# A change to a kernel

A Trainium2 kernel in raw Bass. Each change is traced through the code before it is run; then its result is given, and at the end why.

## The reference

~~~python
import numpy as np
import jax
import jax.numpy as jnp
def _softmax(x, axis=-1):
    return jax.nn.softmax(x, axis=axis)
def _gelu(x):
    return jax.nn.gelu(x, approximate=True)
def _silu(x):
    return jax.nn.silu(x)
def _sigmoid(x):
    return jax.nn.sigmoid(x)
def _layernorm(x, axis=-1, eps=1e-05):
    m = jnp.mean(x, axis=axis, keepdims=True)
    v = jnp.var(x, axis=axis, keepdims=True)
    return (x - m) / jnp.sqrt(v + eps)
def _scatter_add(tgt, idx, src, axis=0):
    return tgt.at[idx].add(src)
def _segment_sum(src, seg, n):
    return jax.ops.segment_sum(src, seg, n)
kernel_name = 'mk_sandwich_d1_jaxref_r2_b83cda'
def setup_inputs(seed: int=0):
    np.random.seed(seed)
    _w = jnp.asarray
    def _L0_attn_setup():
        import jax, jax.numpy as jnp
        import numpy as np
        B, T, D = (2, 1024, 512)
        H = 16
        DH = D // H
        EPS = 1e-06
        def _feature_map(x):
            return jax.nn.elu(x) + 1.0
        key = jax.random.key(seed)
        ks = jax.random.split(key, 9)
        s = 0.02
        return {'x': jax.random.normal(ks[0], (B, T, D), dtype=jnp.float32), 'Wq': jax.random.normal(ks[1], (D, D), dtype=jnp.float32) * s, 'bq': jnp.zeros((D,), dtype=jnp.float32), 'Wk': jax.random.normal(ks[2], (D, D), dtype=jnp.float32) * s, 'bk': jnp.zeros((D,), dtype=jnp.float32), 'Wv': jax.random.normal(ks[3], (D, D), dtype=jnp.float32) * s, 'bv': jnp.zeros((D,), dtype=jnp.float32), 'Wo': jax.random.normal(ks[4], (D, D), dtype=jnp.float32) * s, 'bo': jnp.zeros((D,), dtype=jnp.float32)}
    _L0_attn_in = _L0_attn_setup()
    def _L0_ffn_setup():
        import jax, jax.numpy as jnp
        import numpy as np
        BLOCK_SIZE = 32
        FP6_E2M3_MAX = 7.5
        def _build_fp6_e2m3_grid():
            vals = set()
            for bits in range(64):
                s = bits >> 5 & 1
                e = bits >> 3 & 3
                m = bits & 7
                v = m / 8.0 if e == 0 else (1.0 + m / 8.0) * 2.0 ** (e - 1)
                vals.add(-v if s else v)
            return np.array(sorted(vals), dtype=np.float32)
        _GRID = jnp.asarray(_build_fp6_e2m3_grid())
        def _nearest_on_grid(x, grid):
            idx = jnp.clip(jnp.searchsorted(grid, x), 0, grid.shape[0] - 1)
            idx_lo = jnp.maximum(idx - 1, 0)
            v_hi = grid[idx]
            v_lo = grid[idx_lo]
            return jnp.where(jnp.abs(x - v_lo) <= jnp.abs(x - v_hi), v_lo, v_hi)
        def _mx_quantize(t, eps=1e-30):
            rows, K = t.shape
            blocks = t.reshape(rows, K // BLOCK_SIZE, BLOCK_SIZE)
            scales = jnp.maximum(jnp.max(jnp.abs(blocks), axis=-1) / FP6_E2M3_MAX, eps)
            q = _nearest_on_grid(blocks / scales[..., None], _GRID)
            return (q, scales)
        key = jax.random.key(seed)
        k1, k2, k3 = jax.random.split(key, 3)
        x = jax.random.normal(k1, (8, 4096, 512), dtype=jnp.float32)
        weight = jax.random.normal(k2, (512, 512), dtype=jnp.float32) * 0.02
        bias = jax.random.normal(k3, (512,), dtype=jnp.float32) * 0.02
        return {'x': x, 'weight': weight, 'bias': bias}
    _L0_ffn_in = _L0_ffn_setup()
    _d = {'L0_attn_x': _L0_attn_in['x'], 'L0_attn_Wq': _L0_attn_in['Wq'], 'L0_attn_bq': _L0_attn_in['bq'], 'L0_attn_Wk': _L0_attn_in['Wk'], 'L0_attn_bk': _L0_attn_in['bk'], 'L0_attn_Wv': _L0_attn_in['Wv'], 'L0_attn_bv': _L0_attn_in['bv'], 'L0_attn_Wo': _L0_attn_in['Wo'], 'L0_attn_bo': _L0_attn_in['bo'], 'L0_ffn_weight': _L0_ffn_in['weight'], 'L0_ffn_bias': _L0_ffn_in['bias']}
    _x0 = _d['L0_attn_x']
    _d['L0_attn_x'] = jax.random.normal(jax.random.fold_in(jax.random.key(seed), 1), (4, 4096, 512), dtype=_x0.dtype)
    del _x0
    return _d
def reference(L0_attn_x, L0_attn_Wq, L0_attn_bq, L0_attn_Wk, L0_attn_bk, L0_attn_Wv, L0_attn_bv, L0_attn_Wo, L0_attn_bo, L0_ffn_weight, L0_ffn_bias):
    def _L0_attn_ref(x, Wq, bq, Wk, bk, Wv, bv, Wo, bo):
        import jax, jax.numpy as jnp
        import numpy as np
        B, T, D = (2, 1024, 512)
        H = 16
        DH = D // H
        EPS = 1e-06
        def _feature_map(x):
            return jax.nn.elu(x) + 1.0
        b, t, d = x.shape
        q = (x @ Wq.T + bq).reshape(b, t, H, DH).transpose(0, 2, 1, 3)
        k = (x @ Wk.T + bk).reshape(b, t, H, DH).transpose(0, 2, 1, 3)
        v = (x @ Wv.T + bv).reshape(b, t, H, DH).transpose(0, 2, 1, 3)
        q = _feature_map(q)
        k = _feature_map(k)
        kv = jnp.einsum('bhtd,bhte->bhtde', k, v)
        kv_cum = jnp.cumsum(kv, axis=2)
        numerator = jnp.einsum('bhtd,bhtde->bhte', q, kv_cum)
        k_cum = jnp.cumsum(k, axis=2)
        denominator = jnp.einsum('bhtd,bhtd->bht', q, k_cum)
        denominator = jnp.maximum(denominator, EPS)[..., None]
        out = numerator / denominator
        out = out.transpose(0, 2, 1, 3).reshape(b, t, d)
        return out @ Wo.T + bo
    def _L0_ffn_ref(x, weight, bias):
        import jax, jax.numpy as jnp
        import numpy as np
        BLOCK_SIZE = 32
        FP6_E2M3_MAX = 7.5
        def _build_fp6_e2m3_grid():
            vals = set()
            for bits in range(64):
                s = bits >> 5 & 1
                e = bits >> 3 & 3
                m = bits & 7
                v = m / 8.0 if e == 0 else (1.0 + m / 8.0) * 2.0 ** (e - 1)
                vals.add(-v if s else v)
            return np.array(sorted(vals), dtype=np.float32)
        _GRID = jnp.asarray(_build_fp6_e2m3_grid())
        def _nearest_on_grid(x, grid):
            idx = jnp.clip(jnp.searchsorted(grid, x), 0, grid.shape[0] - 1)
            idx_lo = jnp.maximum(idx - 1, 0)
            v_hi = grid[idx]
            v_lo = grid[idx_lo]
            return jnp.where(jnp.abs(x - v_lo) <= jnp.abs(x - v_hi), v_lo, v_hi)
        def _mx_quantize(t, eps=1e-30):
            rows, K = t.shape
            blocks = t.reshape(rows, K // BLOCK_SIZE, BLOCK_SIZE)
            scales = jnp.maximum(jnp.max(jnp.abs(blocks), axis=-1) / FP6_E2M3_MAX, eps)
            q = _nearest_on_grid(blocks / scales[..., None], _GRID)
            return (q, scales)
        batch_shape = x.shape[:-1]
        in_features = x.shape[-1]
        x2 = x.astype(jnp.float32).reshape(-1, in_features)
        w2 = weight.astype(jnp.float32)
        xq, xs = _mx_quantize(x2)
        wq, ws = _mx_quantize(w2)
        xd = (xq * xs[..., None]).reshape(x2.shape)
        wd = (wq * ws[..., None]).reshape(w2.shape)
        out = xd @ wd.T + bias
        return out.reshape(*batch_shape, -1)
    x = L0_attn_x
    x = x + _layernorm(_L0_attn_ref(_layernorm(x, axis=-1), L0_attn_Wq, L0_attn_bq, L0_attn_Wk, L0_attn_bk, L0_attn_Wv, L0_attn_bv, L0_attn_Wo, L0_attn_bo), axis=-1)
    x = x + _layernorm(_L0_ffn_ref(_layernorm(x, axis=-1), L0_ffn_weight, L0_ffn_bias), axis=-1)
    return x
_drawn_inputs = setup_inputs
def setup_inputs(seed=0):
    import zlib
    import numpy as np
    out = dict(_drawn_inputs(seed))
    spreads = {'L0_attn_bq': (0.0, 2.0),
     'L0_attn_bk': (0.0, 2.0),
     'L0_attn_bv': (0.0, 0.1),
     'L0_attn_bo': (0.0, 0.1)}
    factors = {'L0_attn_Wq': 22.352, 'L0_attn_Wk': 5.803}
    for name, (base, spread) in spreads.items():
        noise = np.random.default_rng([zlib.crc32(name.encode()), seed]).standard_normal(out[name].shape)
        drawn = base * np.exp(spread * noise) if base else spread * noise
        out[name] = jnp.asarray(drawn.astype(out[name].dtype))
    for name, factor in factors.items():
        out[name] = (out[name] * factor).astype(out[name].dtype)
    return out
~~~

## The kernel

This version passes the check below. Parts that the changes do not touch are left out, as marked.

~~~python
from contextlib import ExitStack
import concourse.bass as bass
from concourse import mybir
F32 = mybir.dt.float32
F32R = mybir.dt.float32r
FP8 = mybir.dt.float8e4
ALU = mybir.AluOpType
ACT = mybir.ActivationFunctionType
AX_X = mybir.AxisListType.X
P = 128
NSEQ, LEN, D = 4, 4096, 512
HEADS, DH = 16, 32
G = D // P
HPG = P // DH
TILES = LEN // P
ROWS = NSEQ * P
BLOCK = 32
NBLK = D // BLOCK
FP6_MAX = 7.5
MX_EPS = 1e-30
DEN_EPS = 1e-6
LN_EPS = 1e-5
FP8_SHIFT = 64.0
WORK0, WORK1, DEN, ATT = range(4)
BANK_ORDER = [
# ... lines 26 to 35 left out
BANK_OF = dict(BANK_ORDER)
STAGES = [stage for stage, _ in BANK_ORDER]
HALVES = 2
HROWS = ROWS // HALVES
SEL_END = (HALVES - 1) * 32 + (G - 1) * HPG
# ... lines 41 to 45 left out
def count(tile, n, per=4):
    return tile * per + n + 1
def build(nc, x, wq, wk, wv, wo, wf, bq, bk, bv, bo, bf, consts, out):
    ctx = ExitStack()
    with ctx:
        def sb(name, shape, dt=F32):
            return ctx.enter_context(nc.sbuf_tensor(name, shape, dt))
        def sem(name):
            return ctx.enter_context(nc.semaphore(name))
        w_hi = {m: sb(f"w{m}_hi", [P, G, D], F32R) for m in "qkvof"}
        w_lo = {m: sb(f"w{m}_lo", [P, G, D], F32R) for m in "qkvof"}
        bias_q = sb("bias_q", [P, G])
        bias_k = sb("bias_k", [P, G])
        minus_bias_q = sb("minus_bias_q", [P, G])
        minus_bias_k = sb("minus_bias_k", [P, G])
        bias_v = sb("bias_v", [P, D])
        bias_o = sb("bias_o", [P, D])
        bias_f = sb("bias_f", [P, D])
        ident = sb("ident", [P, P])
        causal = sb("causal", [P, P])
        den_sel = sb("den_sel", [P, SEL_END + P], F32R)
        bc_sel = sb("bc_sel", [P, G, HALVES, P], F32R)
# ... lines 68 to 72 left out
        exp_t = sb("exp_t", [P, 2, ROWS])
        KT = sb("KT", [P, G, ROWS])
        QT = sb("QT", [P, G, ROWS])
        V = sb("V", [P, NSEQ, D])
        kc = sb("kc", [P, G, ROWS])
        carry = sb("carry", [P, G, NSEQ])
# ... lines 79 to 82 left out
        A = sb("A", [P, HPG, G, P])
        S = sb("S", [P, NSEQ, G, P])
# ... lines 85 to 88 left out
        q8 = sb("q8", [P, NSEQ, D], FP8)
        amax = sb("amax", [P, NSEQ, NBLK])
        xs = sb("xs", [P, NSEQ, NBLK])
        rxs = sb("rxs", [P, NSEQ, NBLK])
        xd = sb("xd", [P, D])
# ... lines 94 to 98 left out
        F_PLACE = [0, 1, 0, 2]
# ... lines 100 to 106 left out
        w_amax = sb("w_amax", [P, G * NBLK])
        work = [ctx.enter_context(nc.psum_tensor(f"work{n}", [P, D], F32)) for n in range(2)]
        den_bank = ctx.enter_context(nc.psum_tensor("den_bank", [P, ROWS], F32))
        att_bank_flat = ctx.enter_context(nc.psum_tensor("att_bank", [P, D], F32))
        att_bank = att_bank_flat[:].rearrange("p (g t) -> p g t", g=G)
        score_bank = [ctx.enter_context(nc.psum_tensor(f"score{j}", [P, G, P], F32)) for j in range(HPG)]
        loaded = sem("loaded")
        x_in_loaded = [sem(f"x_in_loaded{n}") for n in range(2)]
        x_res_loaded = [sem(f"x_res_loaded{n}") for n in range(NSEQ)]
        f_place_free = [sem(f"f_place_free{n}") for n in range(3)]
        half_set = sem("half_set")
        w8_set = sem("w8_set")
        passed = sem("passed")
        set_act = sem("set_act")
        set_dve = sem("set_dve")
        set_pe = sem("set_pe")
        x_tr = sem("x_tr")
        k_mm = sem("k_mm")
        q_mm = sem("q_mm")
# ... lines 126 to 154 left out
        v_set = sem("v_set")
# ... lines 156 to 160 left out
        a_set = sem("a_set")
        oT_set = sem("oT_set")
        s_set = sem("s_set")
# ... lines 164 to 177 left out
        r_set = sem("r_set")
        xd_set = sem("xd_set")
        out_set = sem("out_set")
        STAGE = {"k": KT, "q": QT, "v": V, "o": kc}
        W_DRAM = {"k": wk, "q": wq, "v": wv, "o": wo}
        N_SETUP = 4 + 1 + 2 + 3 + 2 + 2
        freed = {"x": (xT_set, 4), "k": (k_act, 4), "q": (q_act, 4), "v": (v_set, 4), "bc": (qn_set, 4),
                 "kn": (kn_set, 4), "st": (s_set, 4), "o": (o_biased, 4), "xd": (xdT_set, 4),
                 "f": (f_biased, 4), "att": (oT_set, 4), "den": (den_clamped, 1)}
        def wait_apart(engine, semaphore, value):
            engine.wait_ge(semaphore, value)
            engine.sem_inc(passed, 1)
        def bank(stage):
            return [work[0], work[1], den_bank, att_bank_flat][BANK_OF[stage]]
        def had_before(stage, here, before):
            at = STAGES.index(stage)
            for back in range(1, at + len(STAGES) + 1):
                turns, other = (at - back) // len(STAGES), STAGES[(at - back) % len(STAGES)]
                if BANK_OF[other] == BANK_OF[stage] and tile_of(other) in (before if turns else here):
                    return other, turns
            return None
        def product_wait(i, g):
            return (kcq_set[g // 2], count(i, g % 2, 2))
        def low_wait(i, g):
            return (kcq_lo_set[g // 2], count(i, g % 2, 2))
# ... lines 203 to 209 left out
        def _(sp):
            for s in f_place_free:
                sp.sem_inc(s, 16)
            for m in "kqvo":
                sp.dma_start(STAGE[m][:], W_DRAM[m]).then_inc(loaded, 16)
            sp.dma_start(A[:].rearrange("p j g t -> p (j g t)"), wf).then_inc(loaded, 16)
            sp.dma_start(bias_q[:], bq).then_inc(loaded, 16)
            sp.dma_start(bias_k[:], bk).then_inc(loaded, 16)
            for dst, src in ((bias_v, bv), (bias_o, bo), (bias_f, bf)):
                sp.dma_start(dst[:], src.to_broadcast([P, D])).then_inc(loaded, 16)
            sp.dma_start(ident[:], consts[:, 0:P]).then_inc(loaded, 16)
            sp.dma_start(causal[:], consts[:, P:2 * P]).then_inc(loaded, 16)
            sp.dma_start(xd[:, 0:SEL_END + P], consts[:, 2 * P:2 * P + SEL_END + P]).then_inc(loaded, 16)
            sp.dma_start(exp_t[:].rearrange("p u r -> p (u r)"),
                         consts[:, 3 * P + SEL_END:3 * P + SEL_END + HALVES * D]).then_inc(loaded, 16)
            def load_x(tile, b):
                slot = b % 2
                if b >= 2:
                    sp.wait_ge(xn_set, count(tile, b - 2))
                elif not (isinstance(tile, int) and tile == 0):
                    sp.wait_ge(xn_set, count(tile - 1, b + 2))
                sp.dma_start(x_in[:, slot, :], x[b, bass.ts(tile, P), :]).then_inc(x_in_loaded[slot], 16)
            def load_res(tile, b):
                if not (isinstance(tile, int) and tile == 0):
                    sp.wait_ge(out_set, count(tile - 1, b))
                sp.dma_start(x_res[:, b, :], x[b, bass.ts(tile, P), :]).then_inc(x_res_loaded[b], 16)
            def store(tile, b):
                sp.wait_ge(out_set, count(tile, b))
                sp.dma_start(out[b, bass.ts(tile, P), :], f_out[b]).then_inc(f_place_free[F_PLACE[b]], 16)
            def turn(i, prev, cur, nxt):
                if nxt:
                    load_x(i + 1, 0)
                    load_x(i + 1, 1)
                for b in range(NSEQ):
                    if prev:
                        store(i - 1, b)
                    if cur:
                        load_res(i, b)
                    if nxt and b >= 2:
                        load_x(i + 1, b)
            for b in range(NSEQ):
                load_x(0, b)
            turn(0, False, True, True)
            with sp.Fori(1, TILES - 1) as i:
                turn(i, True, True, True)
            turn(TILES - 1, True, True, False)
            turn(TILES, True, False, False)
            for place, s in enumerate(f_place_free):
                sp.wait_ge(s, 16 * (1 + F_PLACE.count(place) * TILES))
        @block.tensor
        def _(pe):
            pe.wait_ge(set_dve, 4)
            for g in range(G):
                if g >= 2:
                    pe.wait_ge(set_dve, 4 + g - 1)
                for c in range(G):
                    last = nc.tensor.transpose(work[g % 2][:, c * P:(c + 1) * P],
                                               A[:, c, g, :], ident[:])
                last.then_inc(set_pe, 1)
            pe.wait_ge(set_dve, 9)
            pe.wait_ge(set_act, 1)
            def take(i, stage, here, before):
                found = had_before(stage, here, before)
                if found is None:
                    return
                other, turns = found
                reader, per = freed[other[0]]
                pe.wait_ge(reader, count(i + turns + tile_of(other), other[1], per))
            def product3(dst, st_hi, st_lo, mv_hi, mv_lo, groups=range(G)):
                for c in groups:
                    nc.tensor.matmul(dst, st_hi(c), mv_hi(c), start=(c == 0), stop=False)
# ... lines 281 to 283 left out
            def by_feature(m, g):
                cols = slice(g * P, (g + 1) * P)
                return product3(bank((m, g))[:], lambda c: w_hi[m][:, c, cols], lambda c: w_lo[m][:, c, cols],
                                lambda c: xT_hi[:, c, :], lambda c: xT_lo[:, c, :])
            def by_row(m, b, hi, lo, cols, groups=range(G)):
                return product3(bank((m, b))[:], lambda c: hi[:, c, cols], lambda c: lo[:, c, cols],
                                lambda c: w_hi[m][:, c, :], lambda c: w_lo[m][:, c, :], groups)
            def transposes(stage, src):
                for g in range(G):
                    last = nc.tensor.transpose(bank(stage)[:, g * P:(g + 1) * P], src(g), ident[:])
                return last
            def turn(i, here, before):
                prev, cur, nxt = -1 in here, 0 in here, 1 in here
                def k(g):
                    if cur:
                        take(i, ("k", g), here, before)
                        if g == 0:
                            pe.wait_ge(xT_set, count(i, 3))
                        by_feature("k", g).then_inc(k_mm, 1)
                def q(g):
                    if cur:
                        take(i, ("q", g), here, before)
                        by_feature("q", g).then_inc(q_mm, 1)
                def v(b, c):
                    if cur:
                        if c == 0:
                            take(i, ("v", b), here, before)
                        last = by_row("v", b, xT_hi, xT_lo, slice(b * P, (b + 1) * P), [c])
                        if c == G - 1:
                            last.then_inc(v_mm, 1)
                def den(g):
                    if cur:
                        if g == 0:
                            take(i, ("den", 0), here, before)
                        pe.wait_ge(*low_wait(i, g))
                        for u in range(HALVES):
                            window = SEL_END - 32 * u - HPG * g
                            sel = den_sel[:, window:window + P]
# ... lines 322 to 324 left out
                            last = nc.tensor.matmul(den_bank[:, 0:HROWS], sel, kcq_lo[:, g % 2, half],
                                                    start=False, stop=(g == G - 1 and u == HALVES - 1))
                        last.then_inc(den_mm, 1)
                def bc(g):
                    if cur:
# ... lines 330 to 336 left out
                def scores(b, g):
                    if cur:
# ... lines 339 to 341 left out
                        for j in range(HPG):
# ... lines 343 to 347 left out
                            if g == G - 1:
                                last.then_inc(score_mm, 1)
                def kn(b):
                    if cur:
                        take(i, ("kn", b), here, before)
                        transposes(("kn", b), lambda g: KT[:, g, b * P:(b + 1) * P]).then_inc(kn_tr, 1)
                def attend(b):
                    if cur:
                        pe.wait_ge(a_set, count(i, b * HPG + HPG - 1, 16))
                        pe.wait_ge(v_set, count(i, b))
                        if not isinstance(i, int) or i > 0:
                            pe.wait_ge(s_set, count(i - 1, b))
                        take(i, ("att", b), here, before)
                        for g in range(G):
                            nc.tensor.matmul(att_bank[:, g, :], S[:, b, g, :], QT[:, g, b * P:(b + 1) * P],
                                             start=True, stop=False, skip_group_check=True)
                            for j in range(HPG):
                                feats = slice((g * HPG + j) * DH, (g * HPG + j + 1) * DH)
                                last = nc.tensor.matmul(att_bank[j * DH:(j + 1) * DH, g, :], V[:, b, feats],
                                                        A[:, j, g, :], start=False, stop=True,
                                                        skip_group_check=True)
                        last.then_inc(att_mm, 1)
                def state(b):
                    if cur:
                        take(i, ("st", b), here, before)
                        pe.wait_ge(kn_set, count(i, b))
                        for g in range(G):
                            for j in range(HPG):
                                feats = slice((g * HPG + j) * DH, (g * HPG + j + 1) * DH)
                                last = nc.tensor.matmul(bank(("st", b))[j * DH:(j + 1) * DH, g * DH:(g + 1) * DH],
                                                        Kn[:, feats], V[:, b, feats], start=True, stop=True)
                        last.then_inc(st_mm, 1)
                def x_transposes(b):
                    if nxt:
                        take(i, ("x", b), here, before)
                        pe.wait_ge(xn_set, count(i + 1, b))
                        transposes(("x", b), lambda g: xn[:, g * P:(g + 1) * P]).then_inc(x_tr, 1)
                def o(tile, b):
                    take(i, ("o", b), here, before)
                    pe.wait_ge(oT_set, count(tile, b))
                    by_row("o", b, oT_hi, oT_lo, slice(0, P)).then_inc(o_mm, 1)
                def xd_transposes(b):
                    if prev:
                        take(i, ("xd", b), here, before)
                        pe.wait_ge(xd_set, count(i - 1, b))
                        transposes(("xd", b), lambda g: xd[:, g * P:(g + 1) * P]).then_inc(xd_tr, 1)
                def f(b):
                    if prev:
                        take(i, ("f", b), here, before)
                        pe.wait_ge(xdT_set, count(i - 1, b))
                        by_row("f", b, xdT_hi[b % 2], xdT_lo[b % 2], slice(0, P)).then_inc(f_mm, 1)
                k(0)
# ... lines 400 to 445 left out
                        o(i, b - 1)
                    attend(b)
                    state(b)
            for b in range(NSEQ):
                found = had_before(("x", b), {1}, set())
                if found:
                    pe.wait_ge(xT_set, count(0, found[0][1]))
                pe.wait_ge(xn_set, count(0, b))
                transposes(("x", b), lambda g: xn[:, g * P:(g + 1) * P]).then_inc(x_tr, 1)
            turn(0, {0, 1}, {1})
            with pe.Fori(1, TILES - 1) as i:
                turn(i, {-1, 0, 1}, {-1, 0, 1})
            turn(TILES - 1, {-1, 0}, {-1, 0, 1})
            turn(TILES, {-1}, {-1, 0})
        @block.scalar
        def _(act):
            act.wait_ge(loaded, 16 * N_SETUP)
            for m in "kqvo":
                nc.scalar.copy(w_hi[m][:], STAGE[m][:])
            nc.scalar.copy(den_sel[:], xd[:, 0:SEL_END + P])
            nc.scalar.copy(bc_sel[:].rearrange("p g u c -> p (g u c)"),
                           exp_t[:].rearrange("p u r -> p (u r)")).then_inc(set_act, 1)
            for g in range(G):
                act.wait_ge(set_pe, g + 1)
                nc.scalar.copy(w_hi["f"][:, g, :], work[g % 2][:]).then_inc(set_act, 1)
            def x_hi(tile, b):
                act.wait_ge(x_tr, count(tile, b))
                nc.scalar.copy(xT_hi[:, :, b * P:(b + 1) * P],
                               bank(("x", b))[:].rearrange("p (g t) -> p g t", g=G)).then_inc(xT_hi_set, 1)
            def norm(tile, n, b, dst, src):
                act.wait_ge(rstd_set[n], count(tile, b))
                return nc.scalar.activation(dst, src, ACT.Identity, bias=shift[n][:, b:b + 1],
                                            scale=rs[n][:, b:b + 1])
            def x_norm(tile, b):
                if b > 0:
                    act.wait_ge(x_tr, count(tile, b - 1))
                elif not (isinstance(tile, int) and tile == 0):
                    act.wait_ge(x_tr, count(tile - 1, 3))
                norm(tile, "x", b, xn[:], x_in[:, b % 2, :]).then_inc(xn_set, 1)
            def feature_map(i, m, g, dst, mm, clamped, done, added):
# ... lines 486 to 491 left out
                nc.scalar.activation(dst[:, g, :], bank((m, g))[:], ACT.Relu, bias=bias[:, g:g + 1]).then_inc(done, 1)
                act.wait_ge(clamped, count(i, g))
                nc.scalar.activation(exp_t[:, g % 2, :], exp_t[:, g % 2, :], ACT.Exp,
                                     scale=-1.0).then_inc(exp_done[m], 1)
            def turn(i, prev, cur, nxt):
                def k(g):
                    if cur:
                        if g >= 2:
                            added = (k_set, count(i, g - 2))
                        elif isinstance(i, int) and i == 0:
                            added = None
                        else:
                            added = (q_set, count(i - 1, g + 2))
                        feature_map(i, "k", g, KT, k_mm, k_clamped, k_act, added)
                def q(g):
                    if cur:
                        added = (q_set, count(i, g - 2)) if g >= 2 else (k_set, count(i, g + 2))
                        feature_map(i, "q", g, QT, q_mm, q_clamped, q_act, added)
# ... lines 510 to 580 left out
            for b in range(NSEQ):
                x_norm(0, b)
                x_hi(0, b)
            turn(0, False, True, True)
            with act.Fori(1, TILES - 1) as i:
                turn(i, True, True, True)
            turn(TILES - 1, True, True, False)
            turn(TILES, True, False, False)
        @block.vector
        def _(dve):
            nc.vector.memset(S[:], 0.0)
            nc.vector.memset(carry[:], 0.0)
            dve.wait_ge(loaded, 16 * N_SETUP)
            nc.vector.tensor_scalar(minus_bias_q[:], bias_q[:], -1.0, None, ALU.mult)
            nc.vector.tensor_scalar(minus_bias_k[:], bias_k[:], -1.0, None, ALU.mult)
            wf_blocks = A[:].rearrange("p j g t -> p (j g t)").rearrange("p (n k) -> p n k", k=BLOCK)
            w8 = q8[:].rearrange("p b d -> p (b d)").rearrange("p (n k) -> p n k", k=BLOCK)
            wide = [P, G * NBLK, BLOCK]
            nc.vector.tensor_reduce(w_amax[:], wf_blocks, AX_X, ALU.max, apply_absolute_value=True).then_inc(set_dve, 1)
            dve.wait_ge(set_dve, 1)
            ws = xs[:].rearrange("p b n -> p (b n)")
            rws = rxs[:].rearrange("p b n -> p (b n)")
            nc.vector.tensor_scalar(ws, w_amax[:], FP8_SHIFT / FP6_MAX, FP8_SHIFT * MX_EPS,
                                    ALU.mult, ALU.max).then_inc(set_dve, 1)
            dve.wait_ge(set_dve, 2)
            nc.vector.reciprocal(rws, ws).then_inc(set_dve, 1)
            dve.wait_ge(set_dve, 3)
            nc.vector.tensor_tensor(w8, wf_blocks, rws.unsqueeze(2).to_broadcast(wide), ALU.mult,
                                    saturate=False).then_inc(w8_set, 1)
            dve.wait_ge(w8_set, 1)
            nc.vector.tensor_tensor(wf_blocks, w8, ws.unsqueeze(2).to_broadcast(wide), ALU.mult).then_inc(set_dve, 1)
            for g in range(G):
                dve.wait_ge(set_act, 2 + g)
                nc.vector.tensor_tensor(w_lo["f"][:, g, :], work[g % 2][:], w_hi["f"][:, g, :].bitcast(F32),
                                        ALU.subtract).then_inc(set_dve, 1)
            for m in "kqvo":
                last = nc.vector.tensor_tensor(w_lo[m][:], STAGE[m][:], w_hi[m][:].bitcast(F32), ALU.subtract)
            last.then_inc(set_dve, 1)
            def stats(tile, n, b, src):
                nc.vector.bn_stats(bn[n][:, b, :], src).then_inc(seen[n], 1)
                wait_apart(dve, seen[n], count(tile, b))
                nc.vector.bn_aggr(mv[n][:, b, :], bn[n][:, b, :]).then_inc(joined[n], 1)
                dve.wait_ge(joined[n], count(tile, b))
                nc.vector.tensor_scalar(ve[n][:, b:b + 1], mv[n][:, b, 1:2], LN_EPS, None,
                                        ALU.add).then_inc(var_set[n], 1)
            def x_stats(tile, b):
                dve.wait_ge(x_in_loaded[b % 2], 16 * count(tile, b // 2, 2))
                stats(tile, "x", b, x_in[:, b % 2, :])
            def x_lo(tile, b):
                dve.wait_ge(xT_hi_set, count(tile, b))
                cols = slice(b * P, (b + 1) * P)
                nc.vector.tensor_tensor(xT_lo[:, :, cols], bank(("x", b))[:].rearrange("p (g t) -> p g t", g=G),
                                        xT_hi[:, :, cols].bitcast(F32), ALU.subtract).then_inc(xT_set, 1)
            def turn(i, prev, cur, nxt):
# ... lines 635 to 639 left out
                def scan(g):
                    if cur:
                        dve.wait_ge(k_set, count(i, g))
                        if isinstance(i, int) and i == 0 and g == 0:
                            dve.wait_ge(set_dve, 9)
                        for b in range(NSEQ):
                            cols = slice(b * P, (b + 1) * P)
                            last = nc.vector.tensor_tensor_scan(kc[:, g, cols], KT[:, g, cols], KT[:, g, cols],
                                                                carry[:, g, b:b + 1], ALU.add, ALU.bypass)
                            last.then_inc(scanned, 1)
                        dve.wait_ge(scanned, count(i, g * NSEQ + 3, 16))
                        nc.vector.tensor_copy(carry[:, g, :], kc[:, g, :].rearrange("p (b t) -> p b t", b=NSEQ)
                                              [:, :, P - 1]).then_inc(kc_set, 1)
# ... lines 653 to 710 left out
                def r_stats(tile, b):
                    dve.wait_ge(r_set, count(tile, b))
                    stats(tile, "r", b, x_res[:, b, :])
# ... lines 714 to 731 left out
                        nc.vector.tensor_tensor(xdT_lo[b % 2], bank(("xd", b))[:].rearrange("p (g t) -> p g t", g=G),
                                                xdT_hi[b % 2].bitcast(F32), ALU.subtract).then_inc(xdT_set, 1)
# ... lines 734 to 800 left out
                        x_stats(i + 1, b + 1)
                    if cur and b >= 1:
                        r_stats(i, b - 1)
            for b in range(NSEQ):
                x_stats(0, b)
                x_lo(0, b)
            turn(0, False, True, True)
            with dve.Fori(1, TILES - 1) as i:
                turn(i, True, True, True)
# ... lines 810 to 812 left out
        def _(pool):
            nc.gpsimd.memset(minus_half[:], -0.5).then_inc(half_set, 1)
            pool.wait_ge(half_set, 1)
            def rstd(tile, n, b):
                pool.wait_ge(var_set[n], count(tile, b))
                nc.gpsimd.tensor_tensor(rs[n][:, b:b + 1], ve[n][:, b:b + 1], minus_half[:],
                                        ALU.pow).then_inc(rs_set[n], 1)
                wait_apart(pool, rs_set[n], count(tile, b))
                nc.gpsimd.tensor_scalar(shift[n][:, b:b + 1], mv[n][:, b, 0:1], rs[n][:, b:b + 1], -1.0,
                                        ALU.mult, ALU.mult).then_inc(rstd_set[n], 1)
            def turn(i, prev, cur, nxt):
                def residual(tile, b):
                    pool.wait_ge(x_res_loaded[b], 16 * count(tile, 0, 1))
                    pool.wait_ge(o_normed, count(tile, b))
                    nc.gpsimd.tensor_tensor(x_res[:, b, :], x_res[:, b, :], o_buf[:, b % 2, :],
                                            ALU.add).then_inc(r_set, 1)
# ... lines 829 to 848 left out
                def output(b):
                    if prev:
                        pool.wait_ge(f_normed, count(i - 1, b))
                        nc.gpsimd.tensor_tensor(f_out[b], f_out[b], x_res[:, b, :],
                                                ALU.add).then_inc(out_set, 1)
# ... lines 854 to 876 left out
                output(2)
                if prev:
                    rstd(i - 1, "f", 3)
                output(3)
                for b in range(1, NSEQ):
                    if nxt:
                        rstd(i + 1, "x", b)
                    if cur and b >= 2:
                        rstd(i, "r", b - 2)
                    if cur:
                        rstd(i, "o", b - 1)
                        residual(i, b - 1)
            for b in range(NSEQ):
                rstd(0, "x", b)
            turn(0, False, True, True)
            with pool.Fori(1, TILES - 1) as i:
                turn(i, True, True, True)
            turn(TILES - 1, True, True, False)
            turn(TILES, True, False, False)
def shape_constants(np):
    ident = np.eye(P, dtype=np.float32)
    causal = np.triu(np.ones((P, P), np.float32))
# ... lines 899 to 907 left out
def kernel(L0_attn_x, L0_attn_Wq, L0_attn_bq, L0_attn_Wk, L0_attn_bk, L0_attn_Wv, L0_attn_bv,
# ... lines 909 to 912 left out
    def input_major(w):
        return np.ascontiguousarray(np.asarray(w).T.reshape(G, P, D).transpose(1, 0, 2))
    def row(v):
        return np.asarray(v).reshape(1, D)
    def by_group(v):
        return np.ascontiguousarray(np.asarray(v).reshape(G, P).T)
# ... lines 919 to 928 left out
    args = [nc.dram_tensor(f"in_{n}", a.shape, F32, kind="ExternalInput").ap() for n, a in arrays.items()]
    out = nc.dram_tensor("out", (NSEQ, LEN, D), F32, kind="ExternalOutput").ap()
# ... lines 931 to 934 left out
~~~

## The check

Each version is built for the chip and then run in the instruction-level simulator with its race detector on. The run must end, and the outputs must be finite and agree with the reference within bounds. A version can fail by a data race, a semaphore race, a deadlock, NaN or inf, wrong values, a read of memory that it has not written, or a refusal by the build. The simulator fills memory that was never written with NaN and refuses most reads of bytes that still belong to an earlier tile.

## Change 1, to the kernel above

~~~diff
--- before.py
+++ after.py
@@ -110,16 +110,24 @@
         att_bank_flat = ctx.enter_context(nc.psum_tensor("att_bank", [P, D], F32))
         att_bank = att_bank_flat[:].rearrange("p (g t) -> p g t", g=G)
         score_bank = [ctx.enter_context(nc.psum_tensor(f"score{j}", [P, G, P], F32)) for j in range(HPG)]
-        loaded = sem("loaded")
+        wf_loaded = sem("wf_loaded")
+        w_loaded = {m: sem(f"w_loaded_{m}") for m in "kqvo"}
+        small_loaded = sem("small_loaded")
         x_in_loaded = [sem(f"x_in_loaded{n}") for n in range(2)]
         x_res_loaded = [sem(f"x_res_loaded{n}") for n in range(NSEQ)]
         f_place_free = [sem(f"f_place_free{n}") for n in range(3)]
         half_set = sem("half_set")
         w8_set = sem("w8_set")
         passed = sem("passed")
-        set_act = sem("set_act")
-        set_dve = sem("set_dve")
-        set_pe = sem("set_pe")
+        w_hi_set = sem("w_hi_set")
+        w_lo_set = sem("w_lo_set")
+        wf_quantised = sem("wf_quantised")
+        wf_tr = sem("wf_tr")
+        wf_hi_set = sem("wf_hi_set")
+        wf_lo_set = sem("wf_lo_set")
+        minus_set = sem("minus_set")
+        sel_set = sem("sel_set")
+        state_zeroed = sem("state_zeroed")
         x_tr = sem("x_tr")
         k_mm = sem("k_mm")
         q_mm = sem("q_mm")
@@ -178,9 +186,10 @@
         r_set = sem("r_set")
         xd_set = sem("xd_set")
         out_set = sem("out_set")
+        wf_bank = [den_bank, att_bank_flat]
         STAGE = {"k": KT, "q": QT, "v": V, "o": kc}
         W_DRAM = {"k": wk, "q": wq, "v": wv, "o": wo}
-        N_SETUP = 4 + 1 + 2 + 3 + 2 + 2
+        N_WF, N_SMALL = 2, 8
         freed = {"x": (xT_set, 4), "k": (k_act, 4), "q": (q_act, 4), "v": (v_set, 4), "bc": (qn_set, 4),
                  "kn": (kn_set, 4), "st": (s_set, 4), "o": (o_biased, 4), "xd": (xdT_set, 4),
                  "f": (f_biased, 4), "att": (oT_set, 4), "den": (den_clamped, 1)}
@@ -210,18 +219,6 @@
         def _(sp):
             for s in f_place_free:
                 sp.sem_inc(s, 16)
-            for m in "kqvo":
-                sp.dma_start(STAGE[m][:], W_DRAM[m]).then_inc(loaded, 16)
-            sp.dma_start(A[:].rearrange("p j g t -> p (j g t)"), wf).then_inc(loaded, 16)
-            sp.dma_start(bias_q[:], bq).then_inc(loaded, 16)
-            sp.dma_start(bias_k[:], bk).then_inc(loaded, 16)
-            for dst, src in ((bias_v, bv), (bias_o, bo), (bias_f, bf)):
-                sp.dma_start(dst[:], src.to_broadcast([P, D])).then_inc(loaded, 16)
-            sp.dma_start(ident[:], consts[:, 0:P]).then_inc(loaded, 16)
-            sp.dma_start(causal[:], consts[:, P:2 * P]).then_inc(loaded, 16)
-            sp.dma_start(xd[:, 0:SEL_END + P], consts[:, 2 * P:2 * P + SEL_END + P]).then_inc(loaded, 16)
-            sp.dma_start(exp_t[:].rearrange("p u r -> p (u r)"),
-                         consts[:, 3 * P + SEL_END:3 * P + SEL_END + HALVES * D]).then_inc(loaded, 16)
             def load_x(tile, b):
                 slot = b % 2
                 if b >= 2:
@@ -247,8 +244,26 @@
                         load_res(i, b)
                     if nxt and b >= 2:
                         load_x(i + 1, b)
-            for b in range(NSEQ):
-                load_x(0, b)
+            def load(dst, src, signal):
+                sp.dma_start(dst, src).then_inc(signal, 16)
+            load_x(0, 0)
+            load_x(0, 1)
+            load(ident[:], consts[:, 0:P], wf_loaded)
+            load(A[:].rearrange("p j g t -> p (j g t)"), wf, wf_loaded)
+            load(STAGE["k"][:], W_DRAM["k"], w_loaded["k"])
+            load(bias_q[:], bq, small_loaded)
+            load(bias_k[:], bk, small_loaded)
+            load_x(0, 2)
+            load_x(0, 3)
+            load(STAGE["q"][:], W_DRAM["q"], w_loaded["q"])
+            load(causal[:], consts[:, P:2 * P], small_loaded)
+            load(xd[:, 0:SEL_END + P], consts[:, 2 * P:3 * P + SEL_END], small_loaded)
+            load(exp_t[:].rearrange("p u r -> p (u r)"),
+                 consts[:, 3 * P + SEL_END:3 * P + SEL_END + HALVES * D], small_loaded)
+            for dst, src in ((bias_v, bv), (bias_o, bo), (bias_f, bf)):
+                load(dst[:], src.to_broadcast([P, D]), small_loaded)
+            load(STAGE["v"][:], W_DRAM["v"], w_loaded["v"])
+            load(STAGE["o"][:], W_DRAM["o"], w_loaded["o"])
             turn(0, False, True, True)
             with sp.Fori(1, TILES - 1) as i:
                 turn(i, True, True, True)
@@ -258,16 +273,6 @@
                 sp.wait_ge(s, 16 * (1 + F_PLACE.count(place) * TILES))
         @block.tensor
         def _(pe):
-            pe.wait_ge(set_dve, 4)
-            for g in range(G):
-                if g >= 2:
-                    pe.wait_ge(set_dve, 4 + g - 1)
-                for c in range(G):
-                    last = nc.tensor.transpose(work[g % 2][:, c * P:(c + 1) * P],
-                                               A[:, c, g, :], ident[:])
-                last.then_inc(set_pe, 1)
-            pe.wait_ge(set_dve, 9)
-            pe.wait_ge(set_act, 1)
             def take(i, stage, here, before):
                 found = had_before(stage, here, before)
                 if found is None:
@@ -292,6 +297,9 @@
                 for g in range(G):
                     last = nc.tensor.transpose(bank(stage)[:, g * P:(g + 1) * P], src(g), ident[:])
                 return last
+            def weights(i, m):
+                if isinstance(i, int) and i == 0:
+                    pe.wait_ge(w_lo_set, 1 + "kqvo".index(m))
             def turn(i, here, before):
                 prev, cur, nxt = -1 in here, 0 in here, 1 in here
                 def k(g):
@@ -299,15 +307,18 @@
                         take(i, ("k", g), here, before)
                         if g == 0:
                             pe.wait_ge(xT_set, count(i, 3))
+                            weights(i, "k")
                         by_feature("k", g).then_inc(k_mm, 1)
                 def q(g):
                     if cur:
                         take(i, ("q", g), here, before)
+                        weights(i, "q")
                         by_feature("q", g).then_inc(q_mm, 1)
                 def v(b, c):
                     if cur:
                         if c == 0:
                             take(i, ("v", b), here, before)
+                            weights(i, "v")
                         last = by_row("v", b, xT_hi, xT_lo, slice(b * P, (b + 1) * P), [c])
                         if c == G - 1:
                             last.then_inc(v_mm, 1)
@@ -315,6 +326,9 @@
                     if cur:
                         if g == 0:
                             take(i, ("den", 0), here, before)
+                            if isinstance(i, int) and i == 0:
+                                pe.wait_ge(sel_set, 1)
+                                pe.wait_ge(wf_lo_set, G)
                         pe.wait_ge(*low_wait(i, g))
                         for u in range(HALVES):
                             window = SEL_END - 32 * u - HPG * g
@@ -353,14 +367,17 @@
                         transposes(("kn", b), lambda g: KT[:, g, b * P:(b + 1) * P]).then_inc(kn_tr, 1)
                 def attend(b):
                     if cur:
+                        take(i, ("att", b), here, before)
+                        if isinstance(i, int) and i == 0:
+                            pe.wait_ge(state_zeroed, 2)
+                        else:
+                            pe.wait_ge(s_set, count(i - 1, b))
+                        for g in range(G):
+                            nc.tensor.matmul(att_bank[:, g, :], S[:, b, g, :], QT[:, g, b * P:(b + 1) * P],
+                                             start=(g == 0), stop=False, skip_group_check=True)
                         pe.wait_ge(a_set, count(i, b * HPG + HPG - 1, 16))
                         pe.wait_ge(v_set, count(i, b))
-                        if not isinstance(i, int) or i > 0:
-                            pe.wait_ge(s_set, count(i - 1, b))
-                        take(i, ("att", b), here, before)
                         for g in range(G):
-                            nc.tensor.matmul(att_bank[:, g, :], S[:, b, g, :], QT[:, g, b * P:(b + 1) * P],
-                                             start=True, stop=False, skip_group_check=True)
                             for j in range(HPG):
                                 feats = slice((g * HPG + j) * DH, (g * HPG + j + 1) * DH)
                                 last = nc.tensor.matmul(att_bank[j * DH:(j + 1) * DH, g, :], V[:, b, feats],
@@ -385,6 +402,7 @@
                 def o(tile, b):
                     take(i, ("o", b), here, before)
                     pe.wait_ge(oT_set, count(tile, b))
+                    weights(i, "o")
                     by_row("o", b, oT_hi, oT_lo, slice(0, P)).then_inc(o_mm, 1)
                 def xd_transposes(b):
                     if prev:
@@ -446,12 +464,20 @@
                         o(i, b - 1)
                     attend(b)
                     state(b)
+            pe.wait_ge(wf_loaded, 16 * N_WF)
             for b in range(NSEQ):
                 found = had_before(("x", b), {1}, set())
                 if found:
                     pe.wait_ge(xT_set, count(0, found[0][1]))
                 pe.wait_ge(xn_set, count(0, b))
                 transposes(("x", b), lambda g: xn[:, g * P:(g + 1) * P]).then_inc(x_tr, 1)
+            pe.wait_ge(wf_quantised, 4)
+            for g in range(G):
+                if g >= 2:
+                    pe.wait_ge(wf_lo_set, g - 1)
+                for c in range(G):
+                    last = nc.tensor.transpose(wf_bank[g % 2][:, c * P:(c + 1) * P], A[:, c, g, :], ident[:])
+                last.then_inc(wf_tr, 1)
             turn(0, {0, 1}, {1})
             with pe.Fori(1, TILES - 1) as i:
                 turn(i, {-1, 0, 1}, {-1, 0, 1})
@@ -459,15 +485,9 @@
             turn(TILES, {-1}, {-1, 0})
         @block.scalar
         def _(act):
-            act.wait_ge(loaded, 16 * N_SETUP)
-            for m in "kqvo":
-                nc.scalar.copy(w_hi[m][:], STAGE[m][:])
-            nc.scalar.copy(den_sel[:], xd[:, 0:SEL_END + P])
-            nc.scalar.copy(bc_sel[:].rearrange("p g u c -> p (g u c)"),
-                           exp_t[:].rearrange("p u r -> p (u r)")).then_inc(set_act, 1)
-            for g in range(G):
-                act.wait_ge(set_pe, g + 1)
-                nc.scalar.copy(w_hi["f"][:, g, :], work[g % 2][:]).then_inc(set_act, 1)
+            def high(m):
+                act.wait_ge(w_loaded[m], 16)
+                nc.scalar.copy(w_hi[m][:], STAGE[m][:]).then_inc(w_hi_set, 1)
             def x_hi(tile, b):
                 act.wait_ge(x_tr, count(tile, b))
                 nc.scalar.copy(xT_hi[:, :, b * P:(b + 1) * P],
@@ -499,7 +519,7 @@
                         if g >= 2:
                             added = (k_set, count(i, g - 2))
                         elif isinstance(i, int) and i == 0:
-                            added = None
+                            added = (sel_set, 1)
                         else:
                             added = (q_set, count(i - 1, g + 2))
                         feature_map(i, "k", g, KT, k_mm, k_clamped, k_act, added)
@@ -581,6 +601,19 @@
             for b in range(NSEQ):
                 x_norm(0, b)
                 x_hi(0, b)
+                if b == 1:
+                    high("k")
+            act.wait_ge(minus_set, 1)
+            for g in range(G):
+                act.wait_ge(wf_tr, g + 1)
+                nc.scalar.copy(w_hi["f"][:, g, :], wf_bank[g % 2][:]).then_inc(wf_hi_set, 1)
+            high("q")
+            act.wait_ge(small_loaded, 16 * N_SMALL)
+            nc.scalar.copy(den_sel[:], xd[:, 0:SEL_END + P])
+            nc.scalar.copy(bc_sel[:].rearrange("p g u c -> p (g u c)"),
+                           exp_t[:].rearrange("p u r -> p (u r)")).then_inc(sel_set, 1)
+            high("v")
+            high("o")
             turn(0, False, True, True)
             with act.Fori(1, TILES - 1) as i:
                 turn(i, True, True, True)
@@ -588,34 +621,30 @@
             turn(TILES, True, False, False)
         @block.vector
         def _(dve):
-            nc.vector.memset(S[:], 0.0)
-            nc.vector.memset(carry[:], 0.0)
-            dve.wait_ge(loaded, 16 * N_SETUP)
-            nc.vector.tensor_scalar(minus_bias_q[:], bias_q[:], -1.0, None, ALU.mult)
-            nc.vector.tensor_scalar(minus_bias_k[:], bias_k[:], -1.0, None, ALU.mult)
-            wf_blocks = A[:].rearrange("p j g t -> p (j g t)").rearrange("p (n k) -> p n k", k=BLOCK)
-            w8 = q8[:].rearrange("p b d -> p (b d)").rearrange("p (n k) -> p n k", k=BLOCK)
-            wide = [P, G * NBLK, BLOCK]
-            nc.vector.tensor_reduce(w_amax[:], wf_blocks, AX_X, ALU.max, apply_absolute_value=True).then_inc(set_dve, 1)
-            dve.wait_ge(set_dve, 1)
-            ws = xs[:].rearrange("p b n -> p (b n)")
-            rws = rxs[:].rearrange("p b n -> p (b n)")
-            nc.vector.tensor_scalar(ws, w_amax[:], FP8_SHIFT / FP6_MAX, FP8_SHIFT * MX_EPS,
-                                    ALU.mult, ALU.max).then_inc(set_dve, 1)
-            dve.wait_ge(set_dve, 2)
-            nc.vector.reciprocal(rws, ws).then_inc(set_dve, 1)
-            dve.wait_ge(set_dve, 3)
-            nc.vector.tensor_tensor(w8, wf_blocks, rws.unsqueeze(2).to_broadcast(wide), ALU.mult,
-                                    saturate=False).then_inc(w8_set, 1)
-            dve.wait_ge(w8_set, 1)
-            nc.vector.tensor_tensor(wf_blocks, w8, ws.unsqueeze(2).to_broadcast(wide), ALU.mult).then_inc(set_dve, 1)
-            for g in range(G):
-                dve.wait_ge(set_act, 2 + g)
-                nc.vector.tensor_tensor(w_lo["f"][:, g, :], work[g % 2][:], w_hi["f"][:, g, :].bitcast(F32),
-                                        ALU.subtract).then_inc(set_dve, 1)
-            for m in "kqvo":
-                last = nc.vector.tensor_tensor(w_lo[m][:], STAGE[m][:], w_hi[m][:].bitcast(F32), ALU.subtract)
-            last.then_inc(set_dve, 1)
+            def low(m):
+                dve.wait_ge(w_hi_set, 1 + "kqvo".index(m))
+                nc.vector.tensor_tensor(w_lo[m][:], STAGE[m][:], w_hi[m][:].bitcast(F32),
+                                        ALU.subtract).then_inc(w_lo_set, 1)
+            def quantise_wf():
+                dve.wait_ge(wf_loaded, 16 * N_WF)
+                wf_blocks = A[:].rearrange("p j g t -> p (j g t)").rearrange("p (n k) -> p n k", k=BLOCK)
+                w8 = q8[:].rearrange("p b d -> p (b d)").rearrange("p (n k) -> p n k", k=BLOCK)
+                wide = [P, G * NBLK, BLOCK]
+                nc.vector.tensor_reduce(w_amax[:], wf_blocks, AX_X, ALU.max,
+                                        apply_absolute_value=True).then_inc(wf_quantised, 1)
+                dve.wait_ge(wf_quantised, 1)
+                ws = xs[:].rearrange("p b n -> p (b n)")
+                rws = rxs[:].rearrange("p b n -> p (b n)")
+                nc.vector.tensor_scalar(ws, w_amax[:], FP8_SHIFT / FP6_MAX, FP8_SHIFT * MX_EPS,
+                                        ALU.mult, ALU.max).then_inc(wf_quantised, 1)
+                dve.wait_ge(wf_quantised, 2)
+                nc.vector.reciprocal(rws, ws).then_inc(wf_quantised, 1)
+                dve.wait_ge(wf_quantised, 3)
+                nc.vector.tensor_tensor(w8, wf_blocks, rws.unsqueeze(2).to_broadcast(wide), ALU.mult,
+                                        saturate=False).then_inc(w8_set, 1)
+                dve.wait_ge(w8_set, 1)
+                nc.vector.tensor_tensor(wf_blocks, w8, ws.unsqueeze(2).to_broadcast(wide),
+                                        ALU.mult).then_inc(wf_quantised, 1)
             def stats(tile, n, b, src):
                 nc.vector.bn_stats(bn[n][:, b, :], src).then_inc(seen[n], 1)
                 wait_apart(dve, seen[n], count(tile, b))
@@ -641,7 +670,7 @@
                     if cur:
                         dve.wait_ge(k_set, count(i, g))
                         if isinstance(i, int) and i == 0 and g == 0:
-                            dve.wait_ge(set_dve, 9)
+                            dve.wait_ge(state_zeroed, 2)
                         for b in range(NSEQ):
                             cols = slice(b * P, (b + 1) * P)
                             last = nc.vector.tensor_tensor_scan(kc[:, g, cols], KT[:, g, cols], KT[:, g, cols],
@@ -801,9 +830,26 @@
                         x_stats(i + 1, b + 1)
                     if cur and b >= 1:
                         r_stats(i, b - 1)
-            for b in range(NSEQ):
-                x_stats(0, b)
-                x_lo(0, b)
+            x_stats(0, 0)
+            x_stats(0, 1)
+            x_lo(0, 0)
+            x_lo(0, 1)
+            quantise_wf()
+            x_stats(0, 2)
+            x_stats(0, 3)
+            x_lo(0, 2)
+            x_lo(0, 3)
+            dve.wait_ge(small_loaded, 16 * N_SMALL)
+            nc.vector.tensor_scalar(minus_bias_q[:], bias_q[:], -1.0, None, ALU.mult)
+            nc.vector.tensor_scalar(minus_bias_k[:], bias_k[:], -1.0, None, ALU.mult).then_inc(minus_set, 1)
+            low("k")
+            for g in range(G):
+                dve.wait_ge(wf_hi_set, 1 + g)
+                nc.vector.tensor_tensor(w_lo["f"][:, g, :], wf_bank[g % 2][:], w_hi["f"][:, g, :].bitcast(F32),
+                                        ALU.subtract).then_inc(wf_lo_set, 1)
+            low("q")
+            low("v")
+            low("o")
             turn(0, False, True, True)
             with dve.Fori(1, TILES - 1) as i:
                 turn(i, True, True, True)
@@ -877,9 +923,11 @@
                 output(2)
                 if prev:
                     rstd(i - 1, "f", 3)
+                if nxt:
+                    rstd(i + 1, "x", 1)
                 output(3)
                 for b in range(1, NSEQ):
-                    if nxt:
+                    if nxt and b > 1:
                         rstd(i + 1, "x", b)
                     if cur and b >= 2:
                         rstd(i, "r", b - 2)
@@ -888,6 +936,8 @@
                         residual(i, b - 1)
             for b in range(NSEQ):
                 rstd(0, "x", b)
+            nc.gpsimd.memset(S[:], 0.0).then_inc(state_zeroed, 1)
+            nc.gpsimd.memset(carry[:], 0.0).then_inc(state_zeroed, 1)
             turn(0, False, True, True)
             with pool.Fori(1, TILES - 1) as i:
                 turn(i, True, True, True)
~~~

### Trace

1. Hunks in order.
 - Semaphores: `loaded`, `set_act`, `set_dve`, `set_pe` go. `wf_loaded`, four `w_loaded`, `small_loaded` and nine setup semaphores come.
 - `wf_bank = [den_bank, att_bank_flat]` replaces `work`. `N_WF, N_SMALL = 2, 8`.
 - SP: loads are interleaved with `load_x(0, b)`.
 - PE: the `wf` transposes move after the x transposes; `weights` waits are added in k, q, v and o; den gets `sel_set` and `wf_lo_set` waits; attend is split into two loops with `start=(g == 0)`.
 - ACT: `high("k")` comes at b == 1 of the x work, and the other `high(m)`, the `w_hi["f"]` copies and the `den_sel`/`bc_sel` copies follow the x work; `added` becomes `(sel_set, 1)`.
 - DVE: `low(m)`, `quantise_wf`, reordered x work; scan waits `state_zeroed`.
 - Pool: `rstd(i + 1, "x", 1)` moves before `output(3)`; it memsets S and carry.

2. Load counts. `wf_loaded` gets ident and A, 32 = 16 * 2. `small_loaded` gets bias_q, bias_k, causal, xd, exp_t and three broadcasts: eight, 128. Each `w_loaded[m]` gets 16. Every wait asks for the full total, so partial DMA increments cannot satisfy one early. The rewritten slice `2 * P:3 * P + SEL_END` has the old bounds.

3. Does the preamble deadlock? SP issues x0, x1, ident, A, Wk and the q/k biases without waiting. DVE runs `x_stats(0, 0)` and `(0, 1)`, and Pool gives rstd 0 and 1. ACT `x_norm(0, 0)` raises `xn_set` to 1. PE has `wf_loaded` 32 and transposes, ACT runs `x_hi(0, 0)`, then x_norm 1 with `x_tr` 1. `load_x(0, 2)` needs `xn_set` 1 and `load_x(0, 3)` needs 2; both arrive. ACT `high("k")` needs a load issued before `load_x(0, 2)`. DVE `x_lo(0, 0)` and `x_lo(0, 1)` precede quantisation, so PE's bank waits on `xT_set` for early x stages are met. `x_stats(0, 2)` waits 16 * count(0, 1, 2) = 32 on slot 0, and that DMA comes. `x_lo(0, 2)` comes after `x_stats(0, 3)`, whose load needs only `xn_set` 2. No cycle.

4. Second half of the preamble. PE waits `wf_quantised` 4: reduce, scale, reciprocal and final multiply make exactly four, w8 using `w8_set`. PE transposes g = 0 and 1, then g = 2 needs `wf_lo_set` 1 and g = 3 needs 2. ACT waits `minus_set` 1, which DVE raises after `small_loaded` 128 and before `low("k")`. `low("k")` needs `w_hi_set` 1, raised earlier on ACT. DVE's f copies wait `wf_hi_set` 1 to 4. Then q, v and o follow in the same order on both engines, matching `1 + "kqvo".index(m)`. It drains.

5. Are staging buffers overwritten early? KT is written after `k_mm`, and k(0) waits `w_lo_set` 1. QT follows q with 2, V follows v with 3. DVE waited on `w_hi_set`, so ACT's reads are ordered too. A is written only after score matmuls, which follow the f transposes on PE; matmuls complete in order.

6. kc is different: scan formerly waited `set_dve` 9 and now waits only `state_zeroed` 2 and `k_set`. The older access is `low("o")`, a DVE read of kc, and scan is a later DVE write. The Trainium skill states that VectorE's queue is strict FIFO and that the next op starts after the pipe flush; its warning concerns a read after a write. Here scan waits on `k_set`, which a DVE instruction later than `low("o")` raises, so the read is complete before the write. ACT's read of kc is ordered by `w_hi_set` 4 in `low("o")`. The carry read has its Pool writer covered by `state_zeroed` 2.

7. exp_t and xd hold constants until ACT copies them. The first two feature maps receive `(sel_set, 1)`; the lines using it are left out, but later maps pass through the same parameter. PE waits `sel_set` in den(0), ahead of the uses that need its result. The increment rides the second ACT copy, and ACT is FIFO, so den_sel is complete too. minus_bias_q likewise precedes minus_bias_k, which signals.

8. wf_bank and collisions. q waits `w_lo_set` 2, and `low("q")` follows all four `wf_lo_set` increments on DVE, so every q, v, den and att use comes after the readers of the f transposes. den also waits `wf_lo_set` G = 4. Could an x or k stage use den_bank or att_bank? The f transposes g = 0 and 1 wait only `wf_quantised` 4, which DVE reaches before `x_lo(0, 2)`. An x stage 2 or 3 in those banks would race, and so would a k stage. BANK_ORDER is left out, so this cannot be read. It stays a residual risk with no printed line showing such a mapping.

9. attend. For b, g = 0 runs with start=True over 128 partitions. By the Trainium skill's PSUM page that clears the written-bits of the whole bank in all four quadrants. g = 1, 2, 3 with start=False find clear bits and overwrite, setting them. The second loop then accumulates A times V on every quadrant and column block. With start=True on each g, later clears would have lost earlier sums; `start=(g == 0)` avoids that. No other PE write to the bank intervenes. QT read before `a_set`: scores(b, G-1) must precede attend(b) on PE, or `a_set` could not be met, and it reads QT; its own wait is left out. V and A are still read after `a_set` and `v_set`.

10. S. Tile 0 waits `state_zeroed` 2; tile 1 waits `s_set` count(0, b) = b + 1; a middle tile 10 waits 37 + b, and tile 31 waits 121 + b. The S update follows `st_mm`, issued after attend. The Pool memsets touch SBUF, which is legal.

11. Pool reorder. `rstd(i + 1, "x", 1)` needs DVE `x_stats(i + 1, 1)`, hence `load_x(i + 1, 1)`, issued at the top of SP's turn before any store of that turn. `output(3)` feeds only `out_set`, for the store and `load_res(i, 3)`, and that residual comes later. Printed code shows no path from output(3) back to x_stats 1. `if nxt and b > 1` keeps each rstd single; at tiles 31 and 32 nxt is false. Counts stay in order.

12. Other readers. w_hi/w_lo f are read in turn 1, after den's wait. causal and bias readers follow `small_loaded` through DVE's `low("k")` and PE. Eleven more semaphores are a small growth.

13. Forecast: every printed path closes. The riskiest new access is the state half of attend sharing one bank clear, closed by `start=(g == 0)`. The main doubt is the unseen bank map against `wf_bank`. A pass is expected.

Verdict before the run: it passes the check (chance of passing: 83 in 100).

### Result

The version passed the check.

## Why change 1 passed

A near version gave wrong values:

~~~text
output 0 (4, 4096, 512): relative error 2.343e-01 (under 2e-2 is asked for); farthest at (2, 131, 109): -1.8400827646255493 for -0.08916416764259338
~~~

From that version to this one:

~~~diff
--- before.py
+++ after.py
@@ -375,5 +375,5 @@
                         for g in range(G):
                             nc.tensor.matmul(att_bank[:, g, :], S[:, b, g, :], QT[:, g, b * P:(b + 1) * P],
-                                             start=True, stop=False, skip_group_check=True)
+                                             start=(g == 0), stop=False, skip_group_check=True)
                         pe.wait_ge(a_set, count(i, b * HPG + HPG - 1, 16))
                         pe.wait_ge(v_set, count(i, b))
~~~

The easiest place to break is `attend`, where one accumulation per column block became two loops over a shared `att_bank`. Before the change, each `g` issued its state matmul with `start=True` and then its four `V`/`A` matmuls, so a later clear hit blocks already finished. Now all four state matmuls precede every `V`/`A` matmul.

The deciding rule comes from the Trainium skill's PSUM page: a start clears the written-bits, not the data, of the whole 2 KiB bank in each quadrant written, and a matmul without start overwrites where the bit is clear. With `start=(g == 0)` one clear opens the bank, blocks 1 to 3 overwrite and set their bits, and the second loop adds everywhere.

In the near version `start=True` on every `g` leaves only block 3's bits set. The `V`/`A` matmuls then overwrite blocks 0 to 2 and lose `S` times `QT`. The message reports finite wrong values, relative error 2.343e-01. Its farthest element is at token 131, in tile 1, the first tile where `S` need not be zero, which fits. The one differing line ties the message to this cause.

On a chip. No chip run of this version is shown, and a pass in the simulator leaves that open.

The trace in hindsight. The forecast was right. Step 9 decided it and also foretold the near version's fault: "later clears would have lost earlier sums".

Step 6 overstates one rule: "the next op starts after the pipe flush". The VectorE page qualifies this: an op that is not held starts earlier. The page gives no explicit write-after-read guarantee, and what orders the pair is scan's wait on `k_set`, raised on DVE after `low("o")`; the run reported no race there.

Step 8 left the map in `BANK_ORDER` open; the pass settles in the simulator that no early `x` or `k` stage races with `wf_bank`. Steps 5, 7, 9 and 11 leaned partly on left-out lines of scores, feature_map and turn. The other counts recompute correctly, among them 11 added semaphores and waits 37 + b and 121 + b.

To carry over. When a loop of start-then-accumulate groups sharing one PSUM bank and the same quadrants is split so that all openings precede the accumulations, check that only the first opening clears the bank's written-bits in those quadrants.
